# A change to a kernel

A Trainium2 kernel in raw Bass. Each change is traced through the code before it is run; then its result is given, and at the end why.

## The inputs

The reference program's inputs, by name, type and shape:

~~~text
x: float32 [2, 1024, 2048]
ctx_4096: float32 [2, 2048, 2048]
L0_xattn_x1_scale: float32 [1]
L0_xattn_x1_zp: float32 [1]
L0_xattn_x2_scale: float32 [1]
L0_xattn_x2_zp: float32 [1]
L0_ffn_weight: float32 [2048, 2048]
L0_ffn_bias: float32 [2048]
L0_ffn_centroids: float32 [64, 2048]
L0_ffn_assignments: int32 [2048]
~~~

## The kernel

This version passes the check below. Parts that the changes do not touch are left out, as marked.

~~~python
from contextlib import ExitStack
import concourse.bass as bass
from concourse import mybir
ALU = mybir.AluOpType
ACT = mybir.ActivationFunctionType
AX = mybir.AxisListType
F32 = mybir.dt.float32
F16 = mybir.dt.float16
BF16 = mybir.dt.bfloat16
U8 = mybir.dt.uint8
I32 = mybir.dt.int32
P = 128
EPS = 1e-5
TEMPERATURE = 0.1
THRESHOLD = 0.01
ROUND = 1.5 * 2.0 ** 23
ZMAX = 1792.0
XN_SCALE = 1024.0
SPLIT_TOP = 2.0 ** 14
def bass_xattn_ffn(nc, x, xT, ctx_t, params, w_t, cent_t, bias_t, assign_b, out_t):
    M, D = x.shape
    B, NT, HALVES, _, KH, _ = ctx_t.shape
    NK = HALVES * KH
    MB = M // B
    C = cent_t.shape[2]
    G = 512
    MT = MB // P
    OT = w_t.shape[0]
    GB, GA = MB // G, M // G
    T_ALL = B * NT
    assert B == 2 and NK * P == D and NT * P == D and OT == NT and MT == 8 and GB == 2
    y_dram = nc.dram_tensor("y_spill", (NT, P, M), F32, kind="Internal").ap()
    with ExitStack() as ctx:
        def sb(name, shape, dt):
            return ctx.enter_context(nc.sbuf_tensor(name, shape, dt))
        def sem(name):
            return ctx.enter_context(nc.semaphore(name))
        XY = sb("XY", [P, NT, M], F32)
        XYh = XY[:, :, :].rearrange("p n m -> p (n m)").bitcast(F16).rearrange("p (n m) -> p n m", n=NT)
        R0 = sb("R0", [P, 2 * NK * MB], U8)
        RX = sb("RX", [P, 2 * D * 4], U8)
        xu8 = sb("xu8", [P, D], U8)
        xq = sb("xq", [P, D], F16)
        RC = sb("RC", [P, 2, KH * P * 4], U8)
        cu8 = sb("cu8", [P, 2, KH * P], U8)
        RQ = sb("RQ", [P, 2 * NK * P * 2], U8)
        acc0 = sb("acc0", [P, MB], F32)
        ident = sb("ident", [P, P], F16)
        onesN = sb("onesN", [P, P], F32)
        ones16 = sb("ones16", [P, P], F16)
        par = sb("par", [P, 4], F32)
        cst = sb("cst", [P, 16], F32)
        flag = sb("flag", [P, 1], I32)
        dparts = sb("dparts", [P, 2, 3], BF16)
        dres = sb("dres", [P, 2], F32)
        bnst = sb("bnst", [P, 2, 4, 6], F32)
        mv = sb("mv", [P, 2, 2], F32)
        vst = sb("vst", [P, 2, 6], F32)
        bias_sb = sb("bias_sb", [P, OT], F32)
        wst = sb("wst", [P, 3, 8], F32)
        wbits = sb("wbits", [P, 3, 1], I32)
        rsel = sb("rsel", [P, 2, OT], F32)
        osc = sb("osc", [P, 2, 1], F32)
        ctx_f = [RC[:, h, :].bitcast(F32).rearrange("p (k n) -> p k n", k=KH) for h in range(2)]
        cu = [cu8[:, h, :].rearrange("p (k n) -> p k n", k=KH) for h in range(2)]
        q2 = RQ[:, :].bitcast(F16).rearrange("p (s k n) -> p s k n", s=2, k=NK)
        q1T1 = R0[:, :].bitcast(F16).rearrange("p (k m) -> p k m", k=NK)
        xs = RX[:, :].bitcast(F32).rearrange("p (s d) -> p s d", s=2)
        def q1T(b, k):
            if b == 1:
                return q1T1[:, k, :]
            n, h = NT // 2 + k // 2, k % 2
            return XYh[:, n, 2 * MB + h * MB:2 * MB + (h + 1) * MB]
        lnv = RX[:, :].bitcast(F32).rearrange("p (s m) -> p s m", s=4)
        MR, TT, acc1 = lnv[:, 0, :], [lnv[:, 1, :], lnv[:, 2, :]], lnv[:, 3, :]
        accs = [acc0[:, :], acc1]
        w_f = [RC[:, :, :].rearrange("p s n -> p (s n)").bitcast(F32), R0[:, 0:4 * D].bitcast(F32)]
        w_hi = [R0[:, 4 * D + 4 * D * s:4 * D + 4 * D * s + 2 * D].bitcast(F16).rearrange("p (k o) -> p k o", k=NK)
                for s in range(2)]
        w_lo = [R0[:, 6 * D + 4 * D * s:6 * D + 4 * D * s + 2 * D].bitcast(F16).rearrange("p (k o) -> p k o", k=NK)
                for s in range(2)]
        r0_rest = 12 * D
        c_hi = R0[:, r0_rest:r0_rest + 2 * NK * C].bitcast(F16)
        c_lo = R0[:, r0_rest + 2 * NK * C:r0_rest + 4 * NK * C].bitcast(F16)
        onehot = R0[0:C, r0_rest + 4 * NK * C:r0_rest + 4 * NK * C + 2 * D].bitcast(F16)
        c_f = RQ[:, 0:4 * NK * C].bitcast(F32)
        q_bc = RQ[:, 4 * NK * C:4 * NK * C + 2 * M].bitcast(F16)
        yt = xs
        soft = cu8[:, :, :].rearrange("p s n -> p (s n)").bitcast(F32)
        asg_i = xq[0:C, 0:2 * G].bitcast(I32)
        asg_f, asg_n = acc0[0:C, 0:G], acc0[0:C, G:2 * G]
        t_out = [acc0[:, 0:G], acc0[:, G:2 * G]]
        diag = xq[:, :].rearrange("p (t m) -> p t m", m=P)
        sst = sb("sst", [P, 3, MT], F32)
        qsel = sb("qsel", [P, B * MT], F32)
        hmax = sb("hmax", [P, B, C], F16)
        hall = sb("hall", [P, C], F16)
        csel = sb("csel", [C, 1], F16)
        cidx = sb("cidx", [C, 1], F32)
        cidx_i = sb("cidx_i", [C, 1], I32)
        ps = [ctx.enter_context(nc.psum_tensor(f"ps{i}", [P, G], F32)) for i in range(8)]
        ps_t = [ps[4 + h][:, :].bitcast(F16).rearrange("p (k m) -> p k m", m=P) for h in range(2)]
        (x_in0, x_in1, c_in0, c_in1, par_in, xt_in0, xt_in1, misc_in, asg_in, cent_in, w_in0, w_in1, y_in0, y_in1,
         spilled0, spilled1, stored0, stored1) = [sem(n) for n in (
            "x_in0 x_in1 c_in0 c_in1 par_in xt_in0 xt_in1 misc_in asg_in cent_in w_in0 w_in1 y_in0 y_in1 "
            "spilled0 spilled1 stored0 stored1").split()]
        x_in, c_in, w_in, y_in, stored = [x_in0, x_in1], [c_in0, c_in1], [w_in0, w_in1], [y_in0, y_in1], [stored0, stored1]
        xt_in, spilled = [xt_in0, xt_in1], [spilled0, spilled1]
        consts, const_step, const_ready = [sem(n) for n in "consts const_step const_ready".split()]
        stat_step, var_ready, root_ready, rstd_step, norm_ready, u8_ready, xq_ready, tp_ready, q1_ready = [
            sem(n) for n in "stat_step var_ready root_ready rstd_step norm_ready u8_ready xq_ready tp_ready q1_ready".split()]
        cu8_ready, q2_ready, attn_ready, y_ready, acc_ready = [
            sem(n) for n in "cu8_ready q2_ready attn_ready y_ready acc_ready".split()]
# ... lines 114 to 129 left out
        def place(o, g):
            if isinstance(o, int) and o < 2:
                return 1 + 2 * o + g if g < GB else 3 + 2 * o + g
            return GA * o + g + 1
        INV_S1, INV_S2, S12, NZI1, NZI2, D1, D2, SCRATCH = range(8)
        def wait(eng, s, value):
            if not (isinstance(value, int) and value <= 0):
                eng.wait_ge(s, value)
        def apart(eng, value):
            if not isinstance(value, int):
                eng.sem_inc(waited)
        def col(n):
            return cst[:, n:n + 1]
        block = ctx.enter_context(nc.Block())
        @block.sync
        def _(sp):
            def load_x(t, s):
                wait(sp, u8_ready, t - 1)
                sp.dma_start(xs[:, s, :], x[bass.ts(t, P), :]).then_inc(x_in[s], 16)
            def load_ctx(T):
                for h in range(2):
                    wait(sp, cu8_ready, 2 * T - 1 + h)
                    sp.dma_start(ctx_f[h], ctx_all[T, h]).then_inc(c_in[h], 16)
            ctx_all = ctx_t.rearrange("b n h p k m -> (b n) h p k m")
            xT_v = xT.rearrange("(n p) m -> n p m", p=P)
            def load_xT(b, n, s):
                sp.dma_start(XY[:, n, b * MB:(b + 1) * MB], xT_v[n, :, b * MB:(b + 1) * MB]).then_inc(xt_in[s], 16)
            def spill_y(b, n, s):
                wait(sp, y_ready, (b * NT + n + 1) * GB)
                sp.dma_start(y_dram[n, :, b * MB:(b + 1) * MB], XY[:, n, b * MB:(b + 1) * MB]).then_inc(spilled[s], 16)
            sp.dma_start(par[:, :], params).then_inc(par_in, 16)
            load_x(0, 0)
            load_x(1, 1)
            load_ctx(0)
            load_xT(0, 0, 0)
            load_x(2, 0)
            load_x(3, 1)
            with sp.Fori(2, MT // 2) as j:
                for s in range(2):
                    load_x(2 * j + s, s)
            load_x(MT, 0)
            sp.dma_start(bias_sb[:, :], bias_t).then_inc(misc_in, 16)
            def feed0(i, s, last=False):
                for p in range(2):
                    n = 2 * i + p
                    load_ctx(n + 1)
                    if p == 0 and not last:
                        load_x(MT + i + 1, 1 - s)
                    if not (last and p == 1):
                        load_xT(0, n + 1, 1 - p)
                    spill_y(0, n, p)
            with sp.Fori(0, MT // 2 - 1) as j:
                for s in range(2):
                    feed0(2 * j + s, s)
            feed0(MT - 2, 0)
            feed0(MT - 1, 1, last=True)
            wait(sp, attn_ready, NT * GB)
            load_xT(1, 0, 0)
            def feed1(n, p):
                load_ctx(NT + n + 1)
                load_xT(1, n + 1, 1 - p)
                spill_y(1, n, p)
            with sp.Fori(0, NT // 2 - 1) as i:
                for p in range(2):
                    feed1(2 * i + p, p)
            feed1(NT - 2, 0)
            wait(sp, cu8_ready, 2 * T_ALL)
            sp.dma_start(w_f[0], w_t[0]).then_inc(w_in[0], 16)
            spill_y(1, NT - 1, 1)
            wait(sp, attn_ready, T_ALL * GB)
            sp.dma_start(c_f, cent_t.rearrange("p k c -> p (k c)")).then_inc(cent_in, 16)
            sp.dma_start(w_f[1], w_t[1]).then_inc(w_in[1], 16)
            def load_w(o, s):
                wait(sp, wlo_ready, o - 1)
                sp.dma_start(w_f[s], w_t[o]).then_inc(w_in[s], 16)
            def load_y(o, s):
                sp.dma_start(yt[:, s, :], y_dram[o]).then_inc(y_in[s], 16)
            def store(o, s):
                wait(sp, final_step, 2 * GA * (o + 1))
                sp.dma_start(out_t[o], yt[:, s, :]).then_inc(stored[s], 16)
            wait(sp, lo_ready, T_ALL)
            for s in range(2):
                wait(sp, spilled[s], 16 * T_ALL // 2)
            load_y(0, 0)
            load_y(1, 1)
            load_w(2, 0)
            load_w(3, 1)
            for s in range(2):
                store(s, s)
                wait(sp, stored[s], 16)
                load_y(2 + s, s)
            with sp.Fori(1, OT // 2 - 1) as j:
                for s in range(2):
                    o = 2 * j + s
# ... lines 224 to 228 left out
            for g in range(GA):
                wait(sp, final_step, 2 * (GA * (OT - 1) + g + 1))
                sp.dma_start(out_t[OT - 1, :, g * G:(g + 1) * G], yt[:, 1, g * G:(g + 1) * G]).then_inc(stored[1], 16)
            wait(sp, stored[0], 16 * (OT // 2))
            wait(sp, stored[1], 16 * (OT // 2 - 1 + GA))
        @block.gpsimd
        def _(pool):
            pool.memset(ident[:, :], 0.0).then_inc(consts, 1)
            pool.wait_ge(consts, 1)
            pool.affine_select(out=ident[:, :], in_=ident[:, :], compare_op=ALU.not_equal, fill=1.0,
                               base=0, pattern=[[-1, P]], channel_multiplier=1).then_inc(consts, 1)
            pool.memset(onesN[:, :], 1.0 / D).then_inc(consts, 1)
            pool.memset(ones16[:, :], 1.0).then_inc(consts, 1)
            pool.iota(cidx_i[:, :], pattern=[[0, 1]], base=0, channel_multiplier=1).then_inc(consts, 1)
            pool.wait_ge(consts, 5)
            pool.tensor_copy(cidx[:, :], cidx_i[:, :]).then_inc(consts, 1)
            def over_partitions(o, s):
                wait(pool, wmax_ready, o + 1)
                apart(pool, o)
                pool.partition_all_reduce(wst[:, s, 1:2], wst[:, s, 0:1], P, bass.bass_isa.ReduceOp.max).then_inc(wall_ready, 1)
            over_partitions(0, 0)
            pool.wait_ge(cmax_ready, 1)
            pool.partition_all_reduce(wst[:, 2, 1:2], wst[:, 2, 0:1], P, bass.bass_isa.ReduceOp.max).then_inc(call_ready, 1)
            over_partitions(1, 1)
            pool.wait_ge(consts, 6)
            pool.wait_ge(attn_ready, T_ALL * GB)
            pool.wait_ge(varp_ready, GB)
            for h in range(D // G):
                part = slice(h * G, (h + 1) * G)
                pool.dma_start(asg_i, assign_b[:, part]).then_inc(asg_in, 16)
                pool.wait_ge(asg_in, 16 * (h + 1))
                pool.tensor_copy(asg_f, asg_i).then_inc(onehot_step, 1)
                pool.wait_ge(onehot_step, 5 * h + 1)
                pool.tensor_scalar(asg_n, asg_f, 0.0, float(C), ALU.is_lt, ALU.mult).then_inc(onehot_step, 1)
                pool.wait_ge(onehot_step, 5 * h + 2)
                pool.tensor_tensor(asg_f, asg_f, asg_n, ALU.add).then_inc(onehot_step, 1)
                pool.wait_ge(onehot_step, 5 * h + 3)
                pool.tensor_scalar(asg_f, asg_f, 0.0, float(C - 1), ALU.max, ALU.min).then_inc(onehot_step, 1)
                pool.wait_ge(onehot_step, 5 * h + 4)
                pool.tensor_scalar(onehot[:, part], asg_f, cidx[:, 0:1], None, ALU.is_equal).then_inc(onehot_step, 1)
                pool.wait_ge(onehot_step, 5 * h + 5)
            with pool.Fori(1, OT // 2) as j:
                for s in range(2):
                    over_partitions(2 * j + s, s)
        @block.scalar
        def _(act):
            def root(t, s):
                wait(act, var_ready, t + 1)
                act.activation(vst[:, s, 1:2], vst[:, s, 0:1], ACT.Sqrt).then_inc(root_ready, 1)
            def to_u8(t, s):
                wait(act, norm_ready, t + 1)
                wait(act, xq_ready, t)
                act.activation(xu8[:, :], xs[:, s, :], ACT.Identity, bias=par[:, 1:2]).then_inc(u8_ready, 1)
            def place_q1T(b, t, m):
                for h in range(2):
                    wait(act, tp_ready, 2 * t + h + 1)
                    apart(act, m)
                    if b == 0:
                        dst = XYh[:, NT // 2 + 4 * h:NT // 2 + 4 * h + 4, 2 * MB:4 * MB].rearrange(
                            "p n (h m) -> p n h m", h=2)[:, :, :, bass.ts(m, P)]
                        src = ps_t[h].rearrange("p (n h) m -> p n h m", h=2)
                    else:
                        dst, src = q1T1[:, 8 * h:8 * h + 8, bass.ts(m, P)], ps_t[h]
                    act.activation(dst, src, ACT.Copy).then_inc(q1_ready, 1)
            def dequant_ctx(T, p):
                for h in range(2):
                    wait(act, cu8_ready, 2 * T + h + 1)
                    if h == 0:
                        wait(act, attn_ready, (T - 1) * GB)
                    act.activation(q2[:, p, KH * h:KH * (h + 1), :], cu[h], ACT.Identity, bias=col(NZI2)).then_inc(q2_ready, 1)
            def square(b, j, s):
                wait(act, xc_ready, b * NT + j + 1)
                wait(act, accv_ready, b * NT + j - 1)
                apart(act, j)
                act.activation(TT[s], XY[:, j, b * MB:(b + 1) * MB], ACT.Square).then_inc(sq_ready, 1)
            def high(b, j, s):
                wait(act, xn_ready, b * NT + j + 1)
                apart(act, j)
                act.activation(XYh[:, j, 2 * b * MB:(2 * b + 1) * MB], TT[s], ACT.Copy).then_inc(hi_ready, 1)
            def mean_rows(b):
                for g in range(GB):
                    wait(act, mean_ready, GB * b + g + 1)
                    act.activation(MR[:, g * G:(g + 1) * G], ps[4 + g][:, :], ACT.Copy).then_inc(mu_ready, 1)
            def std_rows(b):
                wait(act, vt_ready, b + 1)
                act.activation(TT[0], MR, ACT.Sqrt).then_inc(vroot_ready, 1)
# ... lines 315 to 319 left out
            def rows(t, s):
                root(t + 1, 1 - s)
                to_u8(t, s)
                place_q1T(0, t - 1, t - 1)
            rows(1, 1)
            with act.Fori(1, MT // 2) as j:
                for s in range(2):
                    rows(2 * j + s, s)
            def step0(i, s, last=False):
                if not last:
                    root(MT + i + 1, 1 - s)
                to_u8(MT + i, s)
                if isinstance(i, int) and i == 0:
                    place_q1T(0, MT - 1, MT - 1)
                else:
                    place_q1T(1, MT + i - 1, i - 1)
                dequant_ctx(2 * i + 1, 1)
                dequant_ctx(2 * i + 2, 0)
            for s in range(2):
                step0(s, s)
            with act.Fori(1, MT // 2 - 1) as j:
                for s in range(2):
                    step0(2 * j + s, s)
            step0(MT - 2, 0)
            step0(MT - 1, 1, last=True)
            place_q1T(1, 2 * MT - 1, MT - 1)
            mean_rows(0)
            def square0(i):
                for p in range(2):
                    dequant_ctx(NT + 2 * i + p + 1, 1 - p)
                    for s in range(2):
                        square(0, 4 * i + 2 * p + s, s)
            square0(0)
            with act.Fori(1, NT // 4) as i:
                square0(i)
            std_rows(0)
            with act.Fori(0, NT // 4 - 1) as i:
                for p in range(2):
                    dequant_ctx(NT + NT // 2 + 2 * i + p + 1, 1 - p)
                    for s in range(2):
                        high(0, 4 * i + 2 * p + s, s)
            dequant_ctx(T_ALL - 1, 1)
            for s in range(4):
                high(0, NT - 4 + s, s % 2)
            def high_w(o, s):
                wait(act, wscale_ready, o + 1)
                if isinstance(o, int) and o < 2:
                    act.wait_ge(attn_ready, T_ALL * GB)
                elif isinstance(o, int) and o < 4:
                    act.wait_ge(dense_ready, place(o - 2, GA - 1))
                else:
                    act.wait_ge(dense_ready, GA * (o - 1))
                act.activation(w_hi[s].rearrange("p k o -> p (k o)"), w_f[s], ACT.Identity,
                               scale=wst[:, s, 4:5]).then_inc(whi_ready, 1)
            mean_rows(1)
            high_w(0, 0)
            act.wait_ge(cscale_step, 4)
            act.activation(c_hi, c_f, ACT.Identity, scale=wst[:, 2, 4:5]).then_inc(chi_ready, 1)
            for j in range(6):
                square(1, j, j % 2)
            high_w(1, 1)
            with act.Fori(3, NT // 2) as i:
                for s in range(2):
                    square(1, 2 * i + s, s)
# ... lines 384 to 387 left out
            for b in range(B):
                act.wait_ge(shift_ready, b + 1)
                act.activation(soft, soft, ACT.Exp, scale=wst[:, 2, 6:7]).then_inc(exp_ready, 1)
            for r in range(GA):
                act.wait_ge(qb_ready, r + 1)
                act.activation(q_bc[:, r * G:(r + 1) * G], ps[7 - r % 2][:, :], ACT.Copy).then_inc(qbc_ready, 1)
            def mask_rows(o, s):
                wait(act, osc_ready, o + 1)
                for g in range(GA):
                    act.wait_ge(dense_ready, place(o, g))
                    wait(act, final_step, 2 * (GA * o + g) - 2)
                    apart(act, o)
                    act.activation(t_out[g % 2], ps[banks[s][g]][:, :], ACT.Identity, scale=osc[:, s, :],
                                   bias=bcol(o)).then_inc(masked_ready, 1)
            def bcol(o):
                return rsel[:, 1, o:o + 1] if isinstance(o, int) else rsel[:, 1, bass.ds(o, 1)]
# ... lines 404 to 414 left out
        def _(dve):
            steps = [0]
            def link(ins):
                steps[0] += 1
                ins.then_inc(const_step, 1)
                dve.wait_ge(const_step, steps[0])
            dve.wait_ge(par_in, 16)
            for a, (s, z, inv, nzi, d) in enumerate(((0, 1, INV_S1, NZI1, D1), (2, 3, INV_S2, NZI2, D2))):
                link(dve.reciprocal(col(inv), par[:, s:s + 1]))
                link(dve.tensor_scalar(col(nzi), par[:, z:z + 1], ZMAX, -ZMAX, ALU.min, ALU.max))
                link(dve.tensor_scalar(col(nzi), col(nzi), ROUND, None, ALU.add))
                link(dve.tensor_scalar(col(nzi), col(nzi), ROUND, -1.0, ALU.subtract, ALU.mult))
                link(dve.scalar_tensor_tensor(out=col(d), in0=col(nzi), scalar=-1.0, in1=par[:, z:z + 1],
                                              op0=ALU.mult, op1=ALU.subtract))
                link(dve.tensor_copy(dres[:, a:a + 1], col(d)))
                for part in range(3):
                    link(dve.tensor_copy(dparts[:, a, part:part + 1], dres[:, a:a + 1]))
                    link(dve.tensor_tensor(dres[:, a:a + 1], dres[:, a:a + 1], dparts[:, a, part:part + 1], ALU.subtract))
            link(dve.tensor_tensor(col(S12), par[:, 0:1], par[:, 2:3], ALU.mult))
            link(dve.tensor_scalar(col(SCRATCH), col(D1), 0.0, None, ALU.not_equal))
            link(dve.tensor_scalar(col(SCRATCH + 1), col(D2), 0.0, None, ALU.not_equal))
            dve.tensor_tensor(flag[:, :], col(SCRATCH), col(SCRATCH + 1), ALU.add).then_inc(const_ready, 1)
            def stats(t, s):
                dve.wait_ge(x_in[s], 16 * (t // 2 + 1))
                for c in range(4):
                    last = dve.bn_stats(bnst[:, s, c, :], xs[:, s, c * 512:(c + 1) * 512])
                last.then_inc(stat_step, 1)
                dve.wait_ge(stat_step, 2 * t + 1)
                apart(dve, t)
                dve.bn_aggr(mv[:, s, :], bnst[:, s, :, :].rearrange("p a b -> p (a b)")).then_inc(stat_step, 1)
                dve.wait_ge(stat_step, 2 * t + 2)
                dve.tensor_scalar(vst[:, s, 0:1], mv[:, s, 1:2], EPS, None, ALU.add).then_inc(var_ready, 1)
            def normalise(t, s):
                v, r, y, a = [vst[:, s, n:n + 1] for n in range(4)]
                dve.wait_ge(root_ready, t + 1)
                dve.reciprocal(y, r).then_inc(rstd_step, 1)
                dve.wait_ge(rstd_step, 4 * t + 1)
                dve.scalar_tensor_tensor(out=a, in0=y, scalar=v, in1=y, op0=ALU.mult, op1=ALU.mult).then_inc(rstd_step, 1)
                dve.wait_ge(rstd_step, 4 * t + 2)
                dve.tensor_scalar(a, a, -0.5, 1.5, ALU.mult, ALU.add).then_inc(rstd_step, 1)
                dve.wait_ge(rstd_step, 4 * t + 3)
                dve.scalar_tensor_tensor(out=a, in0=a, scalar=y, in1=col(INV_S1), op0=ALU.mult, op1=ALU.mult).then_inc(rstd_step, 1)
                dve.wait_ge(rstd_step, 4 * t + 4)
                dve.tensor_scalar(xs[:, s, :], xs[:, s, :], mv[:, s, 0:1], a, ALU.subtract, ALU.mult).then_inc(norm_ready, 1)
            def to_f16(t):
                dve.wait_ge(u8_ready, t + 1)
                wait(dve, tp_ready, 2 * t)
                dve.tensor_scalar(xq[:, :], xu8[:, :], col(NZI1), None, ALU.add).then_inc(xq_ready, 1)
            def quant_ctx(T):
                for h in range(2):
                    dve.wait_ge(c_in[h], 16 * (T + 1))
                    wait(dve, q2_ready, 2 * T - 1 + h)
                    dve.tensor_scalar(cu[h], ctx_f[h], col(INV_S2), par[:, 3:4], ALU.mult, ALU.add).then_inc(cu8_ready, 1)
            def add_attention(b, n, p):
                for g in range(GB):
                    dve.wait_ge(attn_ready, GB * (b * NT + n) + g + 1)
                    if g == 0:
                        dve.wait_ge(xt_in[p], 8 * (b * NT + n - p) + 16)
                    yv = XY[:, n, b * MB + g * G:b * MB + (g + 1) * G]
                    dve.scalar_tensor_tensor(out=yv, in0=ps[2 * p + g][:, :], scalar=col(S12), in1=yv,
                                             op0=ALU.mult, op1=ALU.add).then_inc(y_ready, 1)
            def add_sum(b, n):
                dve.wait_ge(y_ready, GB * (b * NT + n + 1))
                yv = XY[:, n, b * MB:(b + 1) * MB]
                if isinstance(n, int) and n == 0:
                    dve.tensor_copy(accs[b], yv).then_inc(acc_ready, 1)
                else:
                    dve.wait_ge(acc_ready, b * NT + n)
                    dve.tensor_tensor(accs[b], accs[b], yv, ALU.add).then_inc(acc_ready, 1)
            def centre(b, j, s):
                dve.wait_ge(spilled[s], 8 * (b * NT + j - s) + 16)
                v = XY[:, j, b * MB:(b + 1) * MB]
                dve.tensor_tensor(v, v, MR, ALU.subtract).then_inc(xc_ready, 1)
            def add_square(b, j, s):
                dve.wait_ge(sq_ready, b * NT + j + 1)
                if isinstance(j, int) and j == 0:
                    dve.tensor_copy(accs[b], TT[s]).then_inc(accv_ready, 1)
                else:
                    dve.wait_ge(accv_ready, b * NT + j)
                    dve.tensor_tensor(accs[b], accs[b], TT[s], ALU.add).then_inc(accv_ready, 1)
            def inverse_std(b):
                base = 4 * b
                for g in range(GB):
                    dve.wait_ge(varp_ready, GB * b + g + 1)
                    last = dve.tensor_scalar(MR[:, g * G:(g + 1) * G], ps[4 + g][:, :], EPS, None, ALU.add)
                last.then_inc(vt_ready, 1)
                dve.wait_ge(vroot_ready, b + 1)
                dve.reciprocal(TT[0], TT[0]).then_inc(r_step, 1)
                dve.wait_ge(r_step, base + 1)
                dve.tensor_tensor(TT[1], TT[0], TT[0], ALU.mult).then_inc(r_step, 1)
                dve.wait_ge(r_step, base + 2)
                dve.scalar_tensor_tensor(out=MR, in0=TT[1], scalar=-0.5, in1=MR, op0=ALU.mult, op1=ALU.mult).then_inc(r_step, 1)
                dve.wait_ge(r_step, base + 3)
                dve.scalar_tensor_tensor(out=MR, in0=MR, scalar=1.5, in1=TT[0], op0=ALU.add, op1=ALU.mult).then_inc(r_step, 1)
                dve.wait_ge(r_step, base + 4)
            def scale_rows(b, j, s):
                wait(dve, hi_ready, b * NT + j - 1)
                wait(dve, lo_ready, b * NT + j - 1)
                dve.scalar_tensor_tensor(out=TT[s], in0=XY[:, j, b * MB:(b + 1) * MB], scalar=XN_SCALE, in1=MR,
                                         op0=ALU.mult, op1=ALU.mult).then_inc(xn_ready, 1)
            def low(b, j, s):
                dve.wait_ge(hi_ready, b * NT + j + 1)
                dve.tensor_tensor(XYh[:, j, (2 * b + 1) * MB:(2 * b + 2) * MB], TT[s],
                                  XYh[:, j, 2 * b * MB:(2 * b + 1) * MB], ALU.subtract).then_inc(lo_ready, 1)
            stats(0, 0)
            stats(1, 1)
            normalise(0, 0)
            quant_ctx(0)
            def rows(t, s):
                stats(t + 1, 1 - s)
                to_f16(t - 1)
                normalise(t, s)
            rows(1, 1)
            with dve.Fori(1, MT // 2) as j:
                for s in range(2):
                    rows(2 * j + s, s)
            def step0(i, s, last=False):
                if not last:
                    stats(MT + i + 1, 1 - s)
                to_f16(MT + i - 1)
                normalise(MT + i, s)
                for p in range(2):
                    n = 2 * i + p
                    quant_ctx(n + 1)
                    add_attention(0, n, p)
                    add_sum(0, n)
            for s in range(2):
                step0(s, s)
            with dve.Fori(1, MT // 2 - 1) as j:
                for s in range(2):
                    step0(2 * j + s, s)
            step0(MT - 2, 0)
            step0(MT - 1, 1, last=True)
            to_f16(2 * MT - 1)
            dve.wait_ge(mu_ready, GB)
            def half1(i, j, part):
                for p in range(2):
                    n = 2 * i + p
                    if not (isinstance(n, int) and n == NT - 1):
                        quant_ctx(NT + n + 1)
                    for s in range(2):
                        part(2 * j + p, s)
                    add_attention(1, n, p)
                    add_sum(1, n)
            def centre_part(jj, s):
                j = 2 * jj + s
                centre(0, j, s)
                if isinstance(j, int) and j == 0:
                    return
                add_square(0, j - 1, 1 - s)
            def scale_part(jj, s):
                j = 2 * jj + s
                scale_rows(0, j, s)
                if isinstance(j, int) and j == 0:
                    return
                low(0, j - 1, 1 - s)
            half1(0, 0, centre_part)
            with dve.Fori(1, NT // 4) as i:
                half1(i, i, centre_part)
            add_square(0, NT - 1, 1)
            inverse_std(0)
            half1(NT // 4, 0, scale_part)
            with dve.Fori(1, NT // 4 - 1) as i:
                half1(NT // 4 + i, i, scale_part)
            half1(NT // 2 - 1, NT // 4 - 1, scale_part)
            low(0, NT - 1, 1)
            def scale_chain(slot, from_sem, count, step, base):
                big, e, inv_e, sc, inv = [wst[:, slot, n:n + 1] for n in (1, 2, 3, 4, 5)]
                dve.wait_ge(from_sem, count)
                dve.tensor_scalar(big, big, 2.0 ** -100, None, ALU.max).then_inc(step, 1)
                dve.wait_ge(step, base + 1)
                dve.tensor_scalar(wbits[:, slot, :], big.bitcast(I32), 0x7F800000, None, ALU.bitwise_and).then_inc(step, 1)
                dve.wait_ge(step, base + 2)
                e = wbits[:, slot, :].bitcast(F32)
                dve.reciprocal(inv_e, e).then_inc(step, 1)
                dve.wait_ge(step, base + 3)
                dve.tensor_scalar(inv, e, 1.0 / SPLIT_TOP / XN_SCALE, None, ALU.mult)
                return inv_e, sc
            def scale_w(o, s):
                inv_e, sc = scale_chain(s, wall_ready, o + 1, wscale_step, 3 * o)
                dve.tensor_scalar(sc, inv_e, SPLIT_TOP, None, ALU.mult).then_inc(wscale_ready, 1)
            def max_w(o, s):
                dve.wait_ge(w_in[s], 16 * (o // 2 + 1))
                dve.tensor_reduce(wst[:, s, 0:1], w_f[s], AX.X, ALU.max, apply_absolute_value=True).then_inc(wmax_ready, 1)
            def low_w(o, s):
                dve.wait_ge(whi_ready, o + 1)
                dve.scalar_tensor_tensor(out=w_lo[s].rearrange("p k o -> p (k o)"), in0=w_f[s], scalar=wst[:, s, 4:5],
                                         in1=w_hi[s].rearrange("p k o -> p (k o)"), op0=ALU.mult, op1=ALU.subtract)\
                   .then_inc(wlo_ready, 1)
            def centre1(i):
                for s in range(2):
                    j = 2 * i + s
                    centre(1, j, s)
                    if not (isinstance(j, int) and j == 0):
                        add_square(1, j - 1, 1 - s)
            def scale1(i):
                for s in range(2):
                    j = 2 * i + s
                    scale_rows(1, j, s)
                    if not (isinstance(j, int) and j == 0):
                        low(1, j - 1, 1 - s)
# ... lines 616 to 619 left out
            inv_e, sc = scale_chain(2, call_ready, 1, cscale_step, 0)
            dve.tensor_scalar(sc, inv_e, SPLIT_TOP, None, ALU.mult).then_inc(cscale_step, 1)
            dve.wait_ge(cscale_step, 4)
            dve.tensor_scalar(wst[:, 2, 6:7], wst[:, 2, 5:6], 1.0 / TEMPERATURE, None, ALU.mult).then_inc(clo_ready, 1)
            low_w(0, 0)
            dve.wait_ge(chi_ready, 1)
            dve.scalar_tensor_tensor(out=c_lo, in0=c_f, scalar=sc, in1=c_hi, op0=ALU.mult, op1=ALU.subtract).then_inc(clo_ready, 1)
            dve.wait_ge(mu_ready, 2 * GB)
            centre1(0)
            centre1(1)
# ... lines 630 to 643 left out
            def wide(v):
                return v.unsqueeze(2).to_broadcast([P, MT, C])
            def slink(ins, count=[0]):
                count[0] += 1
                ins.then_inc(soft_step, 1)
                dve.wait_ge(soft_step, count[0])
            for b in range(B):
                lg = ps[6 + b][:, :].rearrange("p (t c) -> p t c", c=C)
                dve.wait_ge(logit_ready, b + 1)
                slink(dve.tensor_reduce(mx, lg, AX.X, ALU.max))
                dve.tensor_tensor(sv, lg, wide(mx), ALU.subtract).then_inc(shift_ready, 1)
                dve.wait_ge(exp_ready, b + 1)
                slink(dve.tensor_reduce(sm, sv, AX.X, ALU.add))
# ... lines 657 to 663 left out
            for t in range(B * MT):
                last = dve.tensor_scalar(diag[:, t, :], ident[:, :], qsel[:, t:t + 1], None, ALU.mult)
            last.then_inc(diag_ready, 1)
            dve.wait_ge(count_ready, 1)
            dve.tensor_scalar(csel[:, :], ps[6][0:C, 0:1], 0.0, None, ALU.is_gt).then_inc(csel_ready, 1)
# ... lines 669 to 671 left out
            dve.wait_ge(rsel_ready, 1)
            dve.tensor_tensor(rsel[:, 1, :], rsel[:, 0, :], bias_sb[:, :], ALU.mult).then_inc(rsel_ready, 1)
            dve.wait_ge(rsel_ready, 2)
            dve.wait_ge(qbc_ready, GA)
            def out_scale(o, s):
                wait(dve, masked_ready, GA * (o - 1))
                dve.wait_ge(wscale_ready, o + 1)
                r = rsel[:, 0, o:o + 1] if isinstance(o, int) else rsel[:, 0, bass.ds(o, 1)]
                dve.tensor_tensor(osc[:, s, :], wst[:, s, 5:6], r, ALU.mult).then_inc(osc_ready, 1)
            def finish(o, s):
                dve.wait_ge(y_in[s], 16 * (o // 2 + 1))
                for g in range(GA):
                    n = GA * o + g
                    dve.wait_ge(masked_ready, n + 1)
                    dve.tensor_tensor(t_out[g % 2], t_out[g % 2], q_bc[:, g * G:(g + 1) * G], ALU.mult).then_inc(final_step, 1)
                    dve.wait_ge(final_step, 2 * n + 1)
                    yv = yt[:, s, g * G:(g + 1) * G]
                    dve.tensor_tensor(yv, yv, t_out[g % 2], ALU.add).then_inc(final_step, 1)
            def finish_and_next(o, s, more=True):
                out_scale(o, s)
                if more:
                    max_w(o + 2, s)
                finish(o, s)
                if more:
                    scale_w(o + 2, s)
                    low_w(o + 2, s)
# ... lines 698 to 705 left out
        def _(pe):
            def transposes(t):
                pe.wait_ge(xq_ready, t + 1)
                for h in range(2):
                    wait(pe, q1_ready, 2 * t - 1 + h)
                    for k in range(8):
                        last = pe.transpose(ps_t[h][:, k, :], xq[:, (8 * h + k) * P:(8 * h + k + 1) * P], ident[:, :])
                    last.then_inc(tp_ready, 1)
            def attention(b, n, p, frac):
                T = b * NT + n
                pe.wait_ge(q2_ready, 2 * T + 2)
                for g in range(GB):
                    wait(pe, y_ready, GB * (T - 2) + g + 1)
                    acc = ps[2 * p + g][:, :]
                    if frac:
# ... lines 721 to 729 left out
                    for k in range(NK):
                        last = pe.matmul(acc, q2[:, p, k, :], q1T(b, k)[:, g * G:(g + 1) * G],
                                         start=(k == 0 and not frac), stop=(k == NK - 1))
                    last.then_inc(attn_ready, 1)
            def mean(b, done, s, count):
                for g in range(GB):
                    if g == 0:
                        pe.wait_ge(done, count)
                    pe.matmul(ps[4 + g][:, :], onesN[:, :], accs[b][:, g * G:(g + 1) * G], start=True, stop=True).then_inc(s, 1)
# ... lines 739 to 741 left out
            def batch0(frac):
                def step0(i):
                    transposes(MT - 1 + i)
                    if isinstance(i, int) and i == 0:
                        pe.wait_ge(q1_ready, 2 * MT)
                    attention(0, 2 * i, 0, frac)
                    attention(0, 2 * i + 1, 1, frac)
                step0(0)
                with pe.Fori(1, MT) as i:
                    step0(i)
            def batch1(frac):
                with pe.Fori(0, NT // 4) as i:
                    for p in range(2):
                        attention(1, 2 * i + p, p, frac)
                mean(0, accv_ready, varp_ready, NT)
                with pe.Fori(NT // 4, NT // 2) as i:
                    for p in range(2):
                        attention(1, 2 * i + p, p, frac)
            pe.wait_ge(const_ready, 1)
            fraction = pe.value_load(flag[0:1, 0:1], min_val=0, max_val=2)
            def either(part):
                with pe.If(fraction != 0):
                    part(True)
                with pe.Else():
                    part(False)
# ... lines 767 to 772 left out
            def logits(b):
                for t in range(MT):
                    acc = ps[6 + b][:, t * C:(t + 1) * C]
                    for k in range(NK):
                        hi = XYh[:, k, 2 * b * MB + t * P:2 * b * MB + (t + 1) * P]
                        lo = XYh[:, k, (2 * b + 1) * MB + t * P:(2 * b + 1) * MB + (t + 1) * P]
                        ch, cl = c_hi[:, k * C:(k + 1) * C], c_lo[:, k * C:(k + 1) * C]
                        pe.matmul(acc, hi, ch, start=(k == 0), stop=False)
                        pe.matmul(acc, hi, cl, start=False, stop=False)
                        last = pe.matmul(acc, lo, ch, start=False, stop=(k == NK - 1))
                last.then_inc(logit_ready, 1)
            def dense(s, g, follow=False):
                b, mg = g // GB, g % GB
                acc = ps[banks[s][g]][:, :]
                for k in range(NK):
                    if follow:
                        pe.wait_ge(lo_ready, NT + k + 1)
                    hi = XYh[:, k, 2 * b * MB + mg * G:2 * b * MB + (mg + 1) * G]
                    lo = XYh[:, k, (2 * b + 1) * MB + mg * G:(2 * b + 1) * MB + (mg + 1) * G]
                    pe.matmul(acc, w_hi[s][:, k, :], hi, start=(k == 0), stop=False)
                    pe.matmul(acc, w_hi[s][:, k, :], lo, start=False, stop=False)
                    last = pe.matmul(acc, w_lo[s][:, k, :], hi, start=False, stop=(k == NK - 1))
                last.then_inc(dense_ready, 1)
            pe.wait_ge(lo_ready, NT)
            pe.wait_ge(clo_ready, 2)
# ... lines 798 to 810 left out
            for o in range(OT):
                last = pe.matmul(ps[6][:, 64 + o:65 + o], onehot[:, o * P:(o + 1) * P], csel[:, :], start=True, stop=True)
            last.then_inc(rows_ready, 1)
            pe.wait_ge(diag_ready, 1)
            pe.wait_ge(rsel_ready, 1)
            for r in range(GA):
                wait(pe, qbc_ready, r - 1)
                for c in range(G // P):
                    last = pe.matmul(ps[7 - r % 2][:, c * P:(c + 1) * P], ones16[:, :], diag[:, r * (G // P) + c, :],
                                     start=True, stop=True)
                last.then_inc(qb_ready, 1)
            pe.wait_ge(qbc_ready, GA)
            for g in range(2, GA):
# ... lines 824 to 831 left out
def kernel(x, ctx_4096, L0_xattn_x1_scale, L0_xattn_x1_zp, L0_xattn_x2_scale, L0_xattn_x2_zp,
# ... lines 833 to 852 left out
    args = [nc.dram_tensor(f"in_{k}", a.shape, mybir.dt.from_np(a.dtype), kind="ExternalInput").ap()
            for k, a in arrays.items()]
    args.append(nc.dram_tensor("out_t", (n, P, b * rows), F32, kind="ExternalOutput").ap())
# ... lines 856 to 860 left out
~~~

## The check

Each version is built for the chip and then run in the instruction-level simulator with its race detector on. The run must end, and the outputs must be finite and agree with the reference within bounds. A version can fail by a data race, a semaphore race, a deadlock, NaN or inf, wrong values, a read of memory that it has not written, or a refusal by the build. The simulator fills memory that was never written with NaN and refuses most reads of bytes that still belong to an earlier tile. The race detector takes semaphore waits and drains, with what follows from them, as order. Queue order serves between TensorE's matmuls and transposes, except in the row-tile case below; on another engine it does not order a compute instruction's write after an earlier compute instruction's read, whatever the distance. It also counts as data races, when nothing orders them, two engines on one PSUM bank and 32-partition quadrant, reads included; two matmuls from different row tiles of one tiling mode into one bank and quadrant; and two Pool instructions in which different Q7 cores both read or both write the same 16 partitions, the cores being counted from each operand's start partition. A wait on an engine's compute instruction covers its earlier compute instructions. Most reads of SBUF or PSUM bytes last written under another tensor's name are refused, padding included.

## Change 1, to the kernel above

~~~diff
--- before.py
+++ after.py
@@ -65,7 +65,12 @@
         cu = [cu8[:, h, :].rearrange("p (k n) -> p k n", k=KH) for h in range(2)]
         q2 = RQ[:, :].bitcast(F16).rearrange("p (s k n) -> p s k n", s=2, k=NK)
         q1T1 = R0[:, :].bitcast(F16).rearrange("p (k m) -> p k m", k=NK)
-        xs = RX[:, :].bitcast(F32).rearrange("p (s d) -> p s d", s=2)
+        yt = RX[:, :].bitcast(F32).rearrange("p (s d) -> p s d", s=2)
+        XR = 4
+        def xs(t):
+            return XY[:, bass.ds(2 * (t % XR), 2), MB:2 * MB]
+        def xs_part(t, c):
+            return XY[:, 2 * (t % XR) + c // 2, MB + (c % 2) * G:MB + (c % 2) * G + G]
         def q1T(b, k):
             if b == 1:
                 return q1T1[:, k, :]
@@ -85,7 +90,6 @@
         onehot = R0[0:C, r0_rest + 4 * NK * C:r0_rest + 4 * NK * C + 2 * D].bitcast(F16)
         c_f = RQ[:, 0:4 * NK * C].bitcast(F32)
         q_bc = RQ[:, 4 * NK * C:4 * NK * C + 2 * M].bitcast(F16)
-        yt = xs
         soft = cu8[:, :, :].rearrange("p s n -> p (s n)").bitcast(F32)
         asg_i = xq[0:C, 0:2 * G].bitcast(I32)
         asg_f, asg_n = acc0[0:C, 0:G], acc0[0:C, G:2 * G]
@@ -144,8 +148,10 @@
         @block.sync
         def _(sp):
             def load_x(t, s):
-                wait(sp, u8_ready, t - 1)
-                sp.dma_start(xs[:, s, :], x[bass.ts(t, P), :]).then_inc(x_in[s], 16)
+                wait(sp, u8_ready, t - XR + 1)
+                wait(sp, x_in[s], 8 * (t - s))
+                apart(sp, t)
+                sp.dma_start(xs(t), x[bass.ts(t, P), :].rearrange("p (h m) -> p h m", h=2)).then_inc(x_in[s], 16)
             def load_ctx(T):
                 for h in range(2):
                     wait(sp, cu8_ready, 2 * T - 1 + h)
@@ -154,17 +160,15 @@
             xT_v = xT.rearrange("(n p) m -> n p m", p=P)
             def load_xT(b, n, s):
                 sp.dma_start(XY[:, n, b * MB:(b + 1) * MB], xT_v[n, :, b * MB:(b + 1) * MB]).then_inc(xt_in[s], 16)
-            def spill_y(b, n, s):
-                wait(sp, y_ready, (b * NT + n + 1) * GB)
-                sp.dma_start(y_dram[n, :, b * MB:(b + 1) * MB], XY[:, n, b * MB:(b + 1) * MB]).then_inc(spilled[s], 16)
             sp.dma_start(par[:, :], params).then_inc(par_in, 16)
             load_x(0, 0)
             load_x(1, 1)
             load_ctx(0)
             load_xT(0, 0, 0)
-            load_x(2, 0)
-            load_x(3, 1)
-            with sp.Fori(2, MT // 2) as j:
+            with sp.Fori(1, XR // 2) as j:
+                for s in range(2):
+                    load_x(2 * j + s, s)
+            with sp.Fori(XR // 2, MT // 2) as j:
                 for s in range(2):
                     load_x(2 * j + s, s)
             load_x(MT, 0)
@@ -177,7 +181,6 @@
                         load_x(MT + i + 1, 1 - s)
                     if not (last and p == 1):
                         load_xT(0, n + 1, 1 - p)
-                    spill_y(0, n, p)
             with sp.Fori(0, MT // 2 - 1) as j:
                 for s in range(2):
                     feed0(2 * j + s, s)
@@ -188,14 +191,12 @@
             def feed1(n, p):
                 load_ctx(NT + n + 1)
                 load_xT(1, n + 1, 1 - p)
-                spill_y(1, n, p)
             with sp.Fori(0, NT // 2 - 1) as i:
                 for p in range(2):
                     feed1(2 * i + p, p)
             feed1(NT - 2, 0)
             wait(sp, cu8_ready, 2 * T_ALL)
             sp.dma_start(w_f[0], w_t[0]).then_inc(w_in[0], 16)
-            spill_y(1, NT - 1, 1)
             wait(sp, attn_ready, T_ALL * GB)
             sp.dma_start(c_f, cent_t.rearrange("p k c -> p (k c)")).then_inc(cent_in, 16)
             sp.dma_start(w_f[1], w_t[1]).then_inc(w_in[1], 16)
@@ -246,6 +247,14 @@
                 wait(pool, wmax_ready, o + 1)
                 apart(pool, o)
                 pool.partition_all_reduce(wst[:, s, 1:2], wst[:, s, 0:1], P, bass.bass_isa.ReduceOp.max).then_inc(wall_ready, 1)
+            def spill_y(b, n, s):
+                wait(pool, y_ready, (b * NT + n + 1) * GB)
+                apart(pool, n)
+                pool.dma_start(y_dram[n, :, b * MB:(b + 1) * MB], XY[:, n, b * MB:(b + 1) * MB]).then_inc(spilled[s], 16)
+            for b in range(B):
+                with pool.Fori(0, NT // 2) as i:
+                    for s in range(2):
+                        spill_y(b, 2 * i + s, s)
             over_partitions(0, 0)
             pool.wait_ge(cmax_ready, 1)
             pool.partition_all_reduce(wst[:, 2, 1:2], wst[:, 2, 0:1], P, bass.bass_isa.ReduceOp.max).then_inc(call_ready, 1)
@@ -278,7 +287,8 @@
             def to_u8(t, s):
                 wait(act, norm_ready, t + 1)
                 wait(act, xq_ready, t)
-                act.activation(xu8[:, :], xs[:, s, :], ACT.Identity, bias=par[:, 1:2]).then_inc(u8_ready, 1)
+                apart(act, t)
+                act.activation(xu8[:, :].rearrange("p (h m) -> p h m", h=2), xs(t), ACT.Identity, bias=par[:, 1:2]).then_inc(u8_ready, 1)
             def place_q1T(b, t, m):
                 for h in range(2):
                     wait(act, tp_ready, 2 * t + h + 1)
@@ -296,6 +306,11 @@
                     if h == 0:
                         wait(act, attn_ready, (T - 1) * GB)
                     act.activation(q2[:, p, KH * h:KH * (h + 1), :], cu[h], ACT.Identity, bias=col(NZI2)).then_inc(q2_ready, 1)
+            def quant_ctx(T):
+                for h in range(2):
+                    act.wait_ge(c_in[h], 16 * (T + 1))
+                    wait(act, q2_ready, 2 * T - 1 + h)
+                    act.activation(cu[h], ctx_f[h], ACT.Identity, scale=col(INV_S2), bias=par[:, 3:4]).then_inc(cu8_ready, 1)
             def square(b, j, s):
                 wait(act, xc_ready, b * NT + j + 1)
                 wait(act, accv_ready, b * NT + j - 1)
@@ -346,6 +361,7 @@
             mean_rows(0)
             def square0(i):
                 for p in range(2):
+                    quant_ctx(NT + 2 * i + p + 1)
                     dequant_ctx(NT + 2 * i + p + 1, 1 - p)
                     for s in range(2):
                         square(0, 4 * i + 2 * p + s, s)
@@ -355,9 +371,11 @@
             std_rows(0)
             with act.Fori(0, NT // 4 - 1) as i:
                 for p in range(2):
+                    quant_ctx(NT + NT // 2 + 2 * i + p + 1)
                     dequant_ctx(NT + NT // 2 + 2 * i + p + 1, 1 - p)
                     for s in range(2):
                         high(0, 4 * i + 2 * p + s, s)
+            quant_ctx(T_ALL - 1)
             dequant_ctx(T_ALL - 1, 1)
             for s in range(4):
                 high(0, NT - 4 + s, s % 2)
@@ -435,9 +453,10 @@
             link(dve.tensor_scalar(col(SCRATCH + 1), col(D2), 0.0, None, ALU.not_equal))
             dve.tensor_tensor(flag[:, :], col(SCRATCH), col(SCRATCH + 1), ALU.add).then_inc(const_ready, 1)
             def stats(t, s):
-                dve.wait_ge(x_in[s], 16 * (t // 2 + 1))
+                dve.wait_ge(x_in[s], 8 * (t - s) + 16)
+                apart(dve, t)
                 for c in range(4):
-                    last = dve.bn_stats(bnst[:, s, c, :], xs[:, s, c * 512:(c + 1) * 512])
+                    last = dve.bn_stats(bnst[:, s, c, :], xs_part(t, c))
                 last.then_inc(stat_step, 1)
                 dve.wait_ge(stat_step, 2 * t + 1)
                 apart(dve, t)
@@ -455,7 +474,7 @@
                 dve.wait_ge(rstd_step, 4 * t + 3)
                 dve.scalar_tensor_tensor(out=a, in0=a, scalar=y, in1=col(INV_S1), op0=ALU.mult, op1=ALU.mult).then_inc(rstd_step, 1)
                 dve.wait_ge(rstd_step, 4 * t + 4)
-                dve.tensor_scalar(xs[:, s, :], xs[:, s, :], mv[:, s, 0:1], a, ALU.subtract, ALU.mult).then_inc(norm_ready, 1)
+                dve.tensor_scalar(xs(t), xs(t), mv[:, s, 0:1], a, ALU.subtract, ALU.mult).then_inc(norm_ready, 1)
             def to_f16(t):
                 dve.wait_ge(u8_ready, t + 1)
                 wait(dve, tp_ready, 2 * t)
@@ -550,8 +569,6 @@
             def half1(i, j, part):
                 for p in range(2):
                     n = 2 * i + p
-                    if not (isinstance(n, int) and n == NT - 1):
-                        quant_ctx(NT + n + 1)
                     for s in range(2):
                         part(2 * j + p, s)
                     add_attention(1, n, p)
@@ -574,9 +591,8 @@
             add_square(0, NT - 1, 1)
             inverse_std(0)
             half1(NT // 4, 0, scale_part)
-            with dve.Fori(1, NT // 4 - 1) as i:
+            with dve.Fori(1, NT // 4) as i:
                 half1(NT // 4 + i, i, scale_part)
-            half1(NT // 2 - 1, NT // 4 - 1, scale_part)
             low(0, NT - 1, 1)
             def scale_chain(slot, from_sem, count, step, base):
                 big, e, inv_e, sc, inv = [wst[:, slot, n:n + 1] for n in (1, 2, 3, 4, 5)]
~~~

### Trace

1. The diff in order.
 - `xs` becomes a function. x tile t lives in `XY[:, 2*(t%4) .. +1, MB:2MB]`, and `xs_part` selects one 512-column piece. `yt` takes over the RX view.
 - `load_x` waits on `u8_ready` t-3 and `x_in[s]` 8(t-s), then calls `apart`.
 - `spill_y` leaves SP, taking its `y_ready` wait. The peeled loads 2 and 3 become `Fori(1, 2)`.
 - Pool gains the 32 spills before `over_partitions(0, 0)`.
 - ACT: `to_u8` reads `xs(t)`. `quant_ctx` for T = 17..31 moves there from DVE.
 - DVE: `stats` and `normalise` use the new slots, and the tail of `half1` is folded into the loop.

2. Sizes. The code implies NT=16, MB=1024, M=2048, D=2048. One x tile is 2048 fp32, or two rows of 1024. Slots 0..3 cover XY rows 0..7 in batch 1's columns. `q1T(0, k)` uses rows 8..15 in the same columns, so `place_q1T(0, ...)` cannot hit a slot. `load_xT(0, n)` writes columns 0..1023. Nothing is allocated, so space does not grow.

3. Does a slot get reloaded too early? t=4 waits `u8_ready` >= 1, so `to_u8(0)` is done with slot 0, and statistics and normalisation precede it. t=8 waits for 5, and t=15 waits for 12, which covers tile 11 in slot 3. The reuse holds.

4. Counts on `x_in`: load 2 waits `x_in[0]` >= 16, and load 3 waits `x_in[1]` >= 8(3-1)=16. `stats(2, 0)` waits 32. `stats(15, 1)` waits 8*14+16=128, eight loads. Every reader's value matches one completed load per slot, and two x loads never share a semaphore in flight.

5. In the first loop `wait(sp, u8_ready, t - XR + 1)` gets -1 at t=2 and 0 at t=3, and the helper skips Python integers at or below zero. The printed lines show no symbolic wait below zero.

6. Do the batch-1 xT loads overwrite live x tiles? SP waits `attn_ready` 32 first. PE ran `transposes(14)` before its last batch-0 attention, which needs `xq_ready` 15, and `to_f16(14)` waited `u8_ready` 15. Tiles up to 14 are finished. Tile 15 is in rows 6 and 7. `load_xT(1, 6)` follows `load_ctx(22)`, whose `cu8_ready` values come from ACT's `quant_ctx(21)`, later in ACT order than `to_u8(15)`. That wait closes it. Rows 8..15 held q1T, whose PE reads are covered by `attn_ready` 32.

7. Did the old x loading order the small DVE buffers? By `load_x`'s own wait, `stats(t+1)` used to follow `u8_ready` t, and now follows t-2. The bnst reuse is closed by `stat_step` 2(t-1)+2. `mv` is rewritten by `bn_aggr`, after a wait on `bn_stats(t+1)`, which stands behind `normalise(t-1)` on the same engine, and a wait covers earlier instructions. The same wait serves the vst write. ACT's read of vst was already awaited through `root_ready`.

8. Two producers of `cu8_ready`. DVE gives 34 counts, T=0..16. ACT gives 30, with T=17..24 in `square0`, 25..30 in the second loop, then 31, so the total is 64, which SP waits for. Can ACT's first count stand in for DVE's 34th? ACT ran `dequant_ctx(16, 0)` earlier, waiting 33 and then 34, so it cannot. For the cu reuse, `quant_ctx(17)` waits `q2_ready` 33 and 34, the two dequants of T=16. For the RC reload, `load_ctx(18)` waits 35 and 36.

9. Operands of the ACT quantisation: fp32 SBUF in, u8 out, with `[P,1]` scale and bias, all fp32. The Trainium skill (ScalarE: Activation LUTs) gives `func(scale*in+bias)` with one rounding, where DVE used two ALU steps. The result may differ only very near a rounding tie, by one code. `to_u8` already writes u8 from ACT, so the conversion is the same kind.

10. Deadlock by hand. ACT `quant_ctx(17)` needs `load_ctx(17)`, which needs `attn_ready` 32 and `cu8_ready` 33 and 34, all available. `dequant_ctx(17)` needs `attn_ready` 32. DVE's `add_attention(1, 0)` needs q2 of T=16, done before. At mid point PE's `mean(0, accv_ready, ...)` needs 16 squares, after DVE's `add_attention(1, 7)`, which PE has served. `dequant_ctx(24)` needs attention T=22 finished, served too. Last trip: `quant_ctx(31)` precedes its dequant. Pool's spills end at `y_ready` 64, which DVE reaches before it needs the Pool reduction for the weight scale, on the printed order (lines 616 to 619 are unseen).

11. What did `spill_y` on SP protect? Its `y_ready` wait meant `add_attention(n)` had consumed xT n before `load_xT(n+2)` used the same `xt_in`. Now `load_xT(0, 2, 0)` follows only `cu8_ready` 3 and 4, from `quant_ctx(1)`, which stands before DVE's wait on `xt_in[0]` >= 16. Loads 0 and 2 may both be in flight on one semaphore. On silicon the DMA skill page says such a count can be filled by the later load. Does the check object? The version given as passing has this shape on `spilled`: spills 0 and 2 from one queue, no wait between, while `centre(0, 0, 0)` waits 16. There the simulator accepts successive DMAs of one queue on one semaphore. `xt_in` is likewise served by SP alone. That makes acceptance likely, but not closed by a wait.

12. Spills on Pool: each waits for y, and `centre` waits `spilled` before overwriting the row. SP waits both totals (256 each) before reading `y_dram`. All spills of one semaphore share one queue, as before.

13. RX users: MR, TT and acc1 no longer share bytes with x. `yt` is loaded after `lo_ready` 32, as earlier. `Fori(1, 4)` in the scaling half covers j up to 15.

14. Weighing. Values and slots agree throughout. The riskiest new accesses are the paired `xt_in` loads, which only queue behaviour seems to cover. The riskiest memory reuse, x rows 6 and 7, is closed by `load_ctx`'s `cu8_ready` wait. A pass is the narrow forecast, with a semaphore race the main alternative.

Verdict before the run: it passes the check (chance of passing: 54 in 100).

### Result

The version failed with a semaphore race.

~~~text
SemaphoreRace: DVE (I-2492) waits for semaphore $114 spilled0 >= 16, which can be met by Pool (I-535) (incremented it to 16) and also by Pool (I-535) (incremented it to 128): on hardware the wait may pass after either.
~~~

## Trying a fix

DVE's wait is `centre(0, 0, 0)`, `spilled[0]` >= 16. Spill n=0 raises the count to 16; spill n=14, the eighth on it, to 128. Pool issues them after `y_ready` waits alone, none proving an earlier spill complete, so increments from several can mix into 16. Moving `spill_y` off SP set this off. There, `load_xT(0, 2, 0)` was queued behind spill 0, and spill 2's `y_ready` wait followed DVE's wait for that load; a later completion on the same SP rings likely supplied the order. Each spill must wait for its predecessor on the semaphore: 8*(b*NT+n-s). Waiting where Pool issues serves every `centre`. `load_xT` also lost its `y_ready` order; only `c_in` completions queued behind it remain, so it gets the same explicit wait.

~~~diff
--- before.py
+++ after.py
@@ -160,4 +160,6 @@
             xT_v = xT.rearrange("(n p) m -> n p m", p=P)
             def load_xT(b, n, s):
+                wait(sp, xt_in[s], 8 * (b * NT + n - s))
+                apart(sp, n)
                 sp.dma_start(XY[:, n, b * MB:(b + 1) * MB], xT_v[n, :, b * MB:(b + 1) * MB]).then_inc(xt_in[s], 16)
             sp.dma_start(par[:, :], params).then_inc(par_in, 16)
@@ -250,4 +252,5 @@
             def spill_y(b, n, s):
                 wait(pool, y_ready, (b * NT + n + 1) * GB)
+                wait(pool, spilled[s], 8 * (b * NT + n - s))
                 apart(pool, n)
                 pool.dma_start(y_dram[n, :, b * MB:(b + 1) * MB], XY[:, n, b * MB:(b + 1) * MB]).then_inc(spilled[s], 16)
~~~

Spill n=2 now waits for 16, n=14 for 112, and batch 1's n=0 for 128, so every later increment follows those that `centre` counted. The totals stay 256. `load_xT` waits only for its second predecessor, already issued, so no cycle forms. The first Pool trip waits for zero, which should pass. The remaining risk is a second fault among the new x slots or in the left-out lines, or extra symbolic waits refused by the build; both look less likely than a pass. Chance of passing: 80 in 100.

The patched version passed the check.

The run confirms the spill wait; the patched version was not run on a chip. That wait cures the race, keeps spilling on Pool, and gives up overlap between spills of one semaphore. `centre` waiting for 128 * (b + 1) was another place. The `load_xT` wait was not tested alone. "only `c_in` completions queued behind it remain" is false for `load_xT(0, 2, 0)`: `load_x(9, 1)` first waits `x_in[1]` >= 64.

## Why change 1 failed

The DMA skill page gives the rule: with two DMAs in flight on one semaphore, the later one's early engine completions fill the count. It also makes each increment a strongly ordered write, the likely protection on SP. A chip could be harmed (not run): `centre` writes row 0 with `tensor_tensor(v, v, MR, ...)` while spill 0 may still be reading it, which would put centred data into `y_dram`.

The trace in hindsight. Step 12 went wrong: "all spills of one semaphore share one queue, as before." The queue had moved from SP to Pool, and step 11's reasoning about `spilled` was carried over to it.

Step 11 read the old kernel's pass as acceptance of successive DMAs of one queue on one semaphore. It missed the loads that SP queued between the spills and that DVE awaited. Its "no wait between" was false: SP's `y_ready` wait for spill 2 stood there, and it followed DVE's wait for `load_xT(0, 2, 0)`. Pool's queue carries no awaited load between spills.

Step 11 found the right hazard but placed its risk on `xt_in`. Its "follows only `cu8_ready` 3 and 4" was false as well: SP had already waited for `x_in[1]` >= 64 in `load_x(9, 1)`. That count includes `load_x(3, 1)`, queued behind `load_xT(0, 0, 0)`, and its strongly ordered increments land after that load's on each engine. So loads 0 and 2 were not both in flight. Step 14 repeated the misplaced risk and left the spills out. The failing run named `spilled0`, not `xt_in`. The patched version guards both, so its pass does not tell whether the `xt_in` wait was needed. Step 5's call of `wait` with -1 is unchanged in the patched version, so it did not stop this check.

To carry over. When DMAs that share a semaphore move to another issuing engine, retrace what made each complete before the next was issued. For a wait for an intermediate count of DMA increments, every increment that it does not count must be ordered after the wait or after the increments that it counts. A wait for the producer's data alone need not give either. A wait for the earlier completion does, and so can an awaited completion queued behind the earlier DMA on the same engines.
